# Shorter start of the first graph layer and shorter hand-over to the second: split first selectors, reordered index, row and register loads, last-tile clamp

A Trainium2 kernel in raw Bass, reviewed for correctness before it was run.

## The reference

~~~python
import numpy as np
import jax
import jax.numpy as jnp
def _softmax(x, axis=-1):
    return jax.nn.softmax(x, axis=axis)
def _gelu(x):
    return jax.nn.gelu(x, approximate=True)
def _silu(x):
    return jax.nn.silu(x)
def _sigmoid(x):
    return jax.nn.sigmoid(x)
def _layernorm(x, axis=-1, eps=1e-05):
    m = jnp.mean(x, axis=axis, keepdims=True)
    v = jnp.var(x, axis=axis, keepdims=True)
    return (x - m) / jnp.sqrt(v + eps)
def _scatter_add(tgt, idx, src, axis=0):
    return tgt.at[idx].add(src)
def _segment_sum(src, seg, n):
    return jax.ops.segment_sum(src, seg, n)
kernel_name = 'mk_gnn_ffn_d1_gnn_r8_ff7541'
def setup_inputs(seed: int=0):
    np.random.seed(seed)
    _w = jnp.asarray
    def _rec_inputs():
        import jax
        import jax.numpy as jnp
        _gk = jax.random.key(seed)
        x = -8.776e-05 + 1 * jax.random.normal(jax.random.fold_in(_gk, 1), (1250, 512), jnp.float32)
        _s = jax.random.randint(jax.random.fold_in(_gk, 2), (20000,), 0, 1250, jnp.int32)
        _d = jax.random.randint(jax.random.fold_in(_gk, 3), (20000,), 0, 1250, jnp.int32)
        _loop = jnp.arange(1250, dtype=jnp.int32)
        src = jnp.concatenate([_s, _d, _loop])
        dst = jnp.concatenate([_d, _s, _loop])
        _o = jnp.argsort(dst, stable=True)
        src = src[_o]
        dst = dst[_o]
        return (x, src, dst)
    x, src, dst = _rec_inputs()
    def _L0_gnn_setup():
        import jax, jax.numpy as jnp
        import numpy as np
        N, E, D = (1250, 20000, 512)
        def _graph_conv_max(x, src, dst, W_rel, b, W_root):
            agg = jax.ops.segment_max(x[src], dst, num_segments=N)
            agg = jnp.where(jnp.isfinite(agg), agg, 0.0)
            return agg @ W_rel.T + b + x @ W_root.T
        key = jax.random.key(seed)
        ks = jax.random.split(key, 8)
        x = jax.random.normal(ks[0], (N, D), dtype=jnp.float32)
        edge_index = jax.random.randint(ks[1], (2, E), 0, N, dtype=jnp.int64)
        s = 1.0 / np.sqrt(D)
        W1_rel = jax.random.uniform(ks[2], (D, D), jnp.float32, -s, s)
        b1 = jax.random.uniform(ks[3], (D,), jnp.float32, -s, s)
        W1_root = jax.random.uniform(ks[4], (D, D), jnp.float32, -s, s)
        W2_rel = jax.random.uniform(ks[5], (D, D), jnp.float32, -s, s)
        b2 = jax.random.uniform(ks[6], (D,), jnp.float32, -s, s)
        W2_root = jax.random.uniform(ks[7], (D, D), jnp.float32, -s, s)
        return {'x': x, 'edge_index': edge_index, 'W1_rel': W1_rel, 'b1': b1, 'W1_root': W1_root, 'W2_rel': W2_rel, 'b2': b2, 'W2_root': W2_root}
    _L0_gnn_all = _L0_gnn_setup()
    _L0_gnn_in = {k: v for k, v in _L0_gnn_all.items() if k in ('W1_rel', 'b1', 'W1_root', 'W2_rel', 'b2', 'W2_root')}
    del _L0_gnn_all
    def _L0_ffn_setup():
        import jax, jax.numpy as jnp
        import numpy as np
        B, T, D = (4, 1024, 512)
        E, F, CAP = (8, 256, 512)
        key = jax.random.key(seed)
        ks = jax.random.split(key, 6)
        s = 0.02
        return {'x': jax.random.normal(ks[0], (B, T, D), dtype=jnp.float32), 'Wr': jax.random.normal(ks[1], (D, E), dtype=jnp.float32) * s, 'W1': jax.random.normal(ks[2], (E, D, F), dtype=jnp.float32) * s, 'b1': jax.random.normal(ks[3], (E, F), dtype=jnp.float32) * s, 'W2': jax.random.normal(ks[4], (E, F, D), dtype=jnp.float32) * s, 'b2': jax.random.normal(ks[5], (E, D), dtype=jnp.float32) * s}
    _L0_ffn_all = _L0_ffn_setup()
    _L0_ffn_in = {k: v for k, v in _L0_ffn_all.items() if k in ('Wr', 'W1', 'b1', 'W2', 'b2')}
    del _L0_ffn_all
    return {'x': x, 'src': src, 'dst': dst, 'L0_gnn_W1_rel': _L0_gnn_in['W1_rel'], 'L0_gnn_b1': _L0_gnn_in['b1'], 'L0_gnn_W1_root': _L0_gnn_in['W1_root'], 'L0_gnn_W2_rel': _L0_gnn_in['W2_rel'], 'L0_gnn_b2': _L0_gnn_in['b2'], 'L0_gnn_W2_root': _L0_gnn_in['W2_root'], 'L0_ffn_Wr': _L0_ffn_in['Wr'], 'L0_ffn_W1': _L0_ffn_in['W1'], 'L0_ffn_b1': _L0_ffn_in['b1'], 'L0_ffn_W2': _L0_ffn_in['W2'], 'L0_ffn_b2': _L0_ffn_in['b2']}
def reference(x, src, dst, L0_gnn_W1_rel, L0_gnn_b1, L0_gnn_W1_root, L0_gnn_W2_rel, L0_gnn_b2, L0_gnn_W2_root, L0_ffn_Wr, L0_ffn_W1, L0_ffn_b1, L0_ffn_W2, L0_ffn_b2):
    import jax
    import jax.numpy as jnp
    def _L0_gnn_ref(x, edge_index, W1_rel, b1, W1_root, W2_rel, b2, W2_root):
        import jax, jax.numpy as jnp
        import numpy as np
        N, E, D = (1250, 20000, 512)
        def _graph_conv_max(x, src, dst, W_rel, b, W_root):
            agg = jax.ops.segment_max(x[src], dst, num_segments=N)
            agg = jnp.where(jnp.isfinite(agg), agg, 0.0)
            return agg @ W_rel.T + b + x @ W_root.T
        src, dst = (edge_index[0], edge_index[1])
        h = jax.nn.relu(_graph_conv_max(x, src, dst, W1_rel, b1, W1_root))
        h = jax.nn.relu(_graph_conv_max(h, src, dst, W2_rel, b2, W2_root))
        return h
    def _L0_ffn_ref(x, Wr, W1, b1, W2, b2):
        import jax, jax.numpy as jnp
        import numpy as np
        B, T, D = (4, 1024, 512)
        E, F, CAP = (8, 256, 512)
        Bb, Tt, Dd = x.shape
        N = Bb * Tt
        C = min(CAP, N)
        x_flat = x.reshape(N, Dd)
        logits = x_flat @ Wr
        probs = jax.nn.softmax(logits, axis=0)
        vals, idx = jax.lax.top_k(probs.T, C)
        selected = x_flat[idx]
        h = jax.nn.gelu(jnp.einsum('ecd,edf->ecf', selected, W1) + b1[:, None, :], approximate=False)
        out_e = jnp.einsum('ecf,efd->ecd', h, W2) + b2[:, None, :]
        weighted = vals[..., None] * out_e
        output = jnp.zeros_like(x_flat).at[idx.reshape(-1)].add(weighted.reshape(-1, Dd))
        return output.reshape(Bb, Tt, Dd)
    edge_index = jnp.stack([src, dst])
    x = x + _L0_gnn_ref(_layernorm(x, axis=-1), edge_index, L0_gnn_W1_rel, L0_gnn_b1, L0_gnn_W1_root, L0_gnn_W2_rel, L0_gnn_b2, L0_gnn_W2_root)
    x = x + _L0_ffn_ref(_layernorm(x, axis=-1)[None], L0_ffn_Wr, L0_ffn_W1, L0_ffn_b1, L0_ffn_W2, L0_ffn_b2)[0]
    return x
_drawn_inputs = setup_inputs
def setup_inputs(seed=0):
    import zlib
    import numpy as np
    out = dict(_drawn_inputs(seed))
    spreads = {}
    factors = {'L0_gnn_b1': 6.703,
     'L0_gnn_b2': 3.95,
     'L0_ffn_Wr': 8.0,
     'L0_ffn_W1': 8.0,
     'L0_ffn_b1': 64.0,
     'L0_ffn_W2': 8.0,
     'L0_ffn_b2': 64.0}
    for name, (base, spread) in spreads.items():
        noise = np.random.default_rng([zlib.crc32(name.encode()), seed]).standard_normal(out[name].shape)
        drawn = base * np.exp(spread * noise) if base else spread * noise
        out[name] = jnp.asarray(drawn.astype(out[name].dtype))
    for name, factor in factors.items():
        out[name] = (out[name] * factor).astype(out[name].dtype)
    return out
~~~

## The kernel before

This version passed the check below.

Parts that the change does not touch are left out, as marked.

~~~python
import concourse.bass as bass
from concourse import mybir
from contextlib import ExitStack
import itertools
F32, I32, BF16 = mybir.dt.float32, mybir.dt.int32, mybir.dt.bfloat16
ALU, ACT, AX = mybir.AluOpType, mybir.ActivationFunctionType, mybir.AxisListType
P = 128
N, E, D = 1250, 41250, 512
C = D // P
NX, F = 8, 256
FC = F // P
CAP = 512
NQ = -(-N // P)
NS = NQ * P
LIGHT = N - (NQ - 1) * P
SHADOW = P - LIGHT
DROWS = 125
DLEN = E // DROWS
SLOTS = 12
MAXR = 64
FLYING = 3
LW = MAXR + 8
RUN = LW
ZERO = N
TROWS = N + 1 + P
BIG = 3.4028235e38
TOP = 3.3895313892515355e38
EPS = 1e-5
PAIR = 2
SUBS = SLOTS // PAIR
LAP = 2 * SUBS
SPANS = ((0, LIGHT), (P, NS))
SHIFTS = (28, 24, 20, 16, 12, 8, 4, 0)
NEWTON = 3
RSQRT = 4 + 2 * NEWTON
J = P // NX
NC = 10
CN = N // NC
KP = 2
TC = NC * KP
PAIRS = TC // 2
LCAP = 40
LPAD = LCAP + 16
FIXED = 5
MINP = 2 * (FIXED + 1)
NEG = -3e38
PARTS = ((0, 112), (112, CN))
HPARTS = ((0, 1), (1, 2), (2, 4), (4, 6), (6, 8), (8, NC))
HGROUP = [i for i, (lo, hi) in enumerate(HPARTS) for _ in range(lo, hi)]
HEAVY = 3
GROUPS = ((0, 4), (4, 8), (8, NQ))
FIRST = 2
DOWN = 5
class Chain:
    def __init__(self, eng, sem):
        self.eng, self.sem, self.n = eng, sem, 0
    def do(self, ins):
        ins.then_inc(self.sem, 1)
        self.n += 1
        return self.n
    def link(self, ins):
        n = self.do(ins)
        self.eng.wait_ge(self.sem, n)
        return n
def build(nc, x, src, dst, w1_rel, b1, w1_root, w2_rel, b2, w2_root, wr, fw1, fb1, fw2, fb2, out):
    with ExitStack() as ctx:
        def sb(name, shape, dt=F32):
            return ctx.enter_context(nc.sbuf_tensor(name, shape, dt))
        def ps(name, shape, dt=F32):
            return ctx.enter_context(nc.psum_tensor(name, shape, dt))
        def sem(name):
            return ctx.enter_context(nc.semaphore(name))
        def dram(name, shape, dt=F32):
            return nc.dram_tensor(name, shape, dt, kind="Internal").ap()
# ... lines 75 to 109 left out
        LT = sb("LT", [P, NS])
# ... lines 111 to 211 left out
        th, Tv, ti = sb("th", [P, 1], I32), sb("Tv", [P, 1], I32), sb("ti", [P, 1], I32)
        thf, Cv = sb("thf", [P, 1]), sb("Cv", [P, 1])
        cn = sb("cn", [P, 1])
        wtok = sb("wtok", [P, NQ, NX])
        prow = ps("prow", [P, 3 * 512])
        pt0, pt1, pg = (prow[:, 512 * i:512 * i + 512] for i in range(3))
        pp = [ps("pp0", [P, 2, 512]), ps("pp1", [P, 2, 512])]
        ph, po = ([pp[i][:, u, :] for u in range(2)] for i in range(2))
        pl = ps("pl", [P, 512])
        names = """x dst small dnx gt gfree gedge gmax edge general w fw fw2 tab src dstf rec recs xs
            ready done fin rT rTe aT aTe gn h sc xin x2 xn nT nTe lg lge xns bn rc ra b2s hc hh hr hm hl nmx exp
            apart_s warm apart_g apart_v out add neg bits bias pairs pa merge mask
            li gr xt xte hb ge ob oe du dg dd dy xo bp wy""".split()
        S = {n: sem("s_" + n) for n in names}
        s_gather = [[sem(f"s_gather{l}_{j}") for j in range(LAP)] for l in range(2)]
        s_ic = [[sem(f"s_ic{l}_{b}") for b in range(2)] for l in range(2)]
        s_sel, s_hot = ([sem(f"{n}{u}") for u in range(2)] for n in ("s_sel", "s_hot"))
        s_rows = [sem(f"s_rows{q}") for q in range(NQ)]
        s_run = [sem(f"s_run{q}") for q in range(NQ)]
        s_hx = [sem(f"s_hx{i}") for i in range(len(HPARTS))]
        s_w1 = [sem(f"s_w1_{e}") for e in range(NX)]
        s_rowsin = [sem(f"s_rowsin{i}") for i in range(3)]
        v, a, t, g, s = nc.vector, nc.scalar, nc.tensor, nc.gpsimd, nc.sync
        cv, ca, ct, cg = (Chain(e, sem(n)) for e, n in ((v, "c_vec"), (a, "c_act"), (t, "c_pe"), (g, "c_pool")))
        def after(eng, chain, n):
# ... lines 237 to 290 left out
        zeros = zrow.bitcast(BF16).unsqueeze(1)
        a.dma_start(hot[CN:CN + 1, :, 0, :], negrow.unsqueeze(1).to_broadcast([1, NC, D])).then_inc(S["neg"], 16)
        a.dma_start(hot[CN:CN + 1, :, 1:3, :].rearrange("p c w d -> p c (w d)"), zeros.to_broadcast([1, NC, 2 * D]))\
            .then_inc(S["neg"], 16)
        for r in range(CN + 1, P):
            a.dma_start(hot[r:r + 1, :, :, :].rearrange("p c w d -> p (c w d)").rearrange("p (i d) -> p i d", d=2 * D),
                        zeros.to_broadcast([1, 3 * NC // 2, 2 * D])).then_inc(S["neg"], 16)
        after(a, cg, n_ident)
        n_nident = ca.do(a.activation(nident[:, :], ident[:, :], ACT.Copy, scale=-1.0))
# ... lines 300 to 309 left out
        HQ = NQ // 2
        xc = x.rearrange("(c p) d -> p c d", p=CN)
        for lo, hi in PARTS:
            s.dma_start(big_x[lo:hi, 0:HQ, :], xc[lo:hi, 0:HQ, :]).then_inc(S["x"], 16)
        s.wait_ge(s_rows[NQ - 1], 16)
        for lo, hi in PARTS:
            s.dma_start(big_x[lo:hi, HQ:NQ, :], xc[lo:hi, HQ:NQ, :]).then_inc(S["x"], 16)
        for i, w in enumerate((w1_rel, w1_root, w2_rel, w2_root)):
            s.dma_start(wraw[:, i, :, :], w.rearrange("(c p) i -> p c i", p=P)).then_inc(S["w"], 16)
# ... lines 319 to 333 left out
        for q in range(NQ):
            if q == NQ - 1:
                g.wait_ge(S["small"], 64)
            g.indirect_dma_start(big_rows[:, q, :], None, dstf,
                                 bass.IndirectOffsetOnAxis(rowi[:, q:q + 1], 0)).then_inc(s_rows[q], 16)
        cg.do(g.memset(ones3[:, :], 1.0))
        cg.link(g.tensor_copy(bparts[0], brow))
# ... lines 341 to 343 left out
        for i in range(3):
            g.dma_start(bias3[i:i + 1, :, :], bparts[i]).then_inc(S["bias"], 16)
        for q in range(NQ):
            v.wait_ge(s_rows[q], 16)
# ... lines 348 to 412 left out
        for i, first in enumerate((2, 1, 0)):
            s.dma_start(recs[:, 1 + 3 * i:4 + 3 * i, :], ranked[:, first:NQ - 1:3, :]).then_inc(S["recs"], 16)
        s.dma_start(k0i[:, :], recd[N - SHADOW - 1:N - SHADOW, 2:3].to_broadcast([P, 1])).then_inc(S["recs"], 16)
        after(a, cg, n_neg)
        after(a, cv, n_mean)
# ... lines 418 to 488 left out
        for q in range(NQ):
            g.indirect_dma_start(runs[:, q, :], None, srcp,
                                 bass.IndirectOffsetOnAxis(starti[:, q:q + 1], 1)).then_inc(s_run[q], 16)
        def input_rows(qs):
            for q in qs:
                g.indirect_dma_start(xs[q], None, x, bass.IndirectOffsetOnAxis(nodei[:, q:q + 1], 0)).then_inc(S["xin"], 16)
        def first_rows(qs):
            for q in qs:
                g.indirect_dma_start(own_row[q], None, tab1,
                                     bass.IndirectOffsetOnAxis(nodei[:, q:q + 1], 0)).then_inc(S["xs"], 16)
        cv.do(v.memset(half3[:, :], 1.5))
        cv.link(v.tensor_scalar(k0s[:, :], shm[:, :], 2.0, -1.0, ALU.mult, ALU.add))
        cv.link(v.tensor_scalar(cap[:, :], k0s[:, :], BIG, None, ALU.mult))
        after(v, cg, n_iota)
        cv.do(v.tensor_copy(pcol[:, :], jji[:, :]))
        n_npcol = cv.do(v.tensor_scalar(npcol[:, :], jji[:, :], -1.0, None, ALU.mult))
        cv.do(v.tensor_scalar(pos[:, :], sdeg[:, :], 0.0, None, ALU.is_gt))
        n_nodei = cv.do(v.tensor_copy(nodei[:, :], node[:, :]))
        after(g, cv, n_nodei)
        input_rows(range(HQ, NQ))
        g.wait_ge(S["tab"], n_tab)
        first_rows(range(HQ, NQ))
        cv.link(v.tensor_tensor(within[:, :, :], kio.unsqueeze(1).to_broadcast([P, NQ, RUN]),
                                scnt[:, :].unsqueeze(2).to_broadcast([P, NQ, RUN]), ALU.is_lt))
        cv.link(v.tensor_copy(nodef[:, :], node[:, :]))
        cv.link(v.tensor_scalar(k0s[:, :], pcol[:, :], float(ZERO + 1), None, ALU.add))
        cv.link(v.tensor_tensor(k0s[:, :], k0s[:, :], nodef[:, 0:1], ALU.subtract))
        cv.link(v.tensor_scalar(k0s[:, :], k0s[:, :], shm[:, :], None, ALU.mult))
        cv.link(v.tensor_tensor(nodef[:, 0:1], nodef[:, 0:1], k0s[:, :], ALU.add))
        n_nodeo = cv.do(v.tensor_copy(nodeo[:, :], nodef[:, :]))
        cv.do(v.memset(left[:, :, :], 0.0))
        for lo, hi in ((0, HQ), (HQ, NQ)):
# ... lines 521 to 575 left out
        def sorted_left(qs):
            n = {q: n_taken for q in qs}
            for it in range(LCAP // 8):
# ... lines 579 to 581 left out
                if it + 1 < LCAP // 8:
                    for q in qs:
                        after(v, cv, n[q])
                        n[q] = cv.do(v.match_replace(out=rest_of[:, q, :], in_to_replace=left[:, q, 8 * it:8 * it + 8],
                                                     in_values=rest_of[:, q, :], imm_value=0.0))
        def differences(lo, hi):
            after(v, cv, cv.n)
            cv.link(v.tensor_tensor(ldiff[:, lo:hi, :], left[:, lo:hi, :],
# ... lines 590 to 603 left out
        n_starts = ct.do(t.matmul(pl[0:1, 32:32 + 2 * NQ + 1], nmax[:, 1:2], tri[:, :], start=True, stop=True))
        for h in range(2):
            n_tt = ct.do(t.transpose(po[1][0:NQ * TC // 2, h * P:h * P + P],
                                     tloc[:, h * NQ // 2:(h + 1) * NQ // 2, :].rearrange("p q k -> p (q k)"), ident[:, :]))
        low(NC - 1)
        after(a, ct, n_tt)
        n_bits = ca.do(a.activation(tbits[0:NQ * TC // 2, :, :], po[1][0:NQ * TC // 2, 0:2 * P].rearrange("p (h m) -> p h m", h=2),
                                    ACT.Copy))
        after(a, ca, n_bits)
        for h in range(2):
            a.dma_start(ttd.rearrange("(h q) (k m) -> h (q k) m", h=2, m=P)[h, :, :], tbits[0:NQ * TC // 2, h, :])\
                .then_inc(S["bits"], 16)
        after(g, ca, n_low[NC - 1])
        first_rows(range(0, HQ))
        def selectors(q):
            a.dma_start(sel[q % 2].rearrange("p k m -> p (k m)"), ttd[q:q + 1, :].to_broadcast([P, TC * P]))\
                .then_inc(s_sel[q % 2], 16)
        def one_hot(q, u):
            a.wait_ge(s_sel[u], q // 2 * 16 + 16)
            a.activation(sel[u], sel[u], ACT.Abs, bias=npcol[:, :]).then_inc(s_hot[u], 1)
            a.wait_ge(s_hot[u], q // 2 * 2 + 1)
            a.activation(sel[u], sel[u], ACT.Relu, bias=ones[:, 0:1], scale=-1.0).then_inc(s_hot[u], 1)
        a.wait_ge(S["bits"], 32)
        selectors(0)
        cv.link(v.scalar_tensor_tensor(fb2_[:, :], fbk[:, :], float(-ZERO), pos[:, :], ALU.add, ALU.mult))
        cv.link(v.scalar_tensor_tensor(fb2_[:, :], fb2_[:, :], float(ZERO), node[:, :], ALU.add, ALU.subtract))
        cv.link(v.scalar_tensor_tensor(fb2_[:, :], fb2_[:, :], good[:, :], node[:, :], ALU.mult, ALU.add))
        cv.link(v.tensor_scalar(fbk[:, :], fb2_[:, :], 1.0, None, ALU.add))
        after(v, ct, n_starts)
        cv.do(v.tensor_scalar(meta1[:, 0:NQ + 1], pl[0:1, 32:32 + NQ + 1], 0.5, None, ALU.mult))
        n_meta1 = cv.do(v.tensor_scalar(meta1[:, NQ + 1:], pl[0:1, 33 + NQ:33 + 2 * NQ], 0.5, -float(FIXED - 3),
                                        ALU.mult, ALU.add))
        after(v, ct, n_wraw)
        n_lists_first = differences(0, FIRST)
        after(v, cv, n_meta1)
        n_meta = cv.link(v.scalar_tensor_tensor(both1[:, :], meta1[:, 0:NQ], 64.0, meta1[:, NQ + 1:], ALU.mult, ALU.add))
        sorted_left(range(FIRST, NQ))
        n_lists = differences(FIRST, NQ)
        after(a, cv, n_meta1)
        starts1 = [a.value_load(meta1[0:1, q:q + 1], min_val=0, max_val=(NQ - 1) * LCAP // 2) * 2 for q in range(NQ)]
        after(a, cv, n_npcol)
        n_idx1s = {}
        for q in range(NQ):
            if q == 0:
                after(a, cv, n_lists_first)
            if q == FIRST:
                selectors(1)
                one_hot(0, 0)
                after(a, cv, n_lists)
            n_idx1 = n_idx1s[q] = ca.do(a.activation(idx1[:, bass.ds(starts1[q], LPAD)], ldiff[:, q, :], ACT.Identity,
                                        bias=fb2_[:, q:q + 1], scale=good[:, :]))
            after(a, ca, n_idx1)
        one_hot(1, 1)
        after(g, ct, ct.n)
        v.wait_ge(S["tab"], n_tab)
        v.wait_ge(S["src"], 32)
        after(t, cv, n_meta)
        after(t, ca, n_low[NC - 1])
        t.wait_ge(S["neg"], 64)
        t.wait_ge(S["bias"], 48)
        v.sem_inc(S["done"], SUBS)
        g.sem_inc(S["ready"], FLYING)
        tables = (tab1, tab2[0:N + 1, :])
        tabc = tab2[0:N, :].rearrange("(c p) d -> p c d", p=CN)
        for l in range(2):
# ... lines 669 to 702 left out
            if l:
                for i, (c0, c1) in enumerate(HPARTS):
                    for lo, hi in PARTS:
                        s.dma_start(stage[lo:hi, c0:c1, :], tabc[lo:hi, c0:c1, :]).then_inc(s_hx[i], 16)
            def landed(n, j):
                s.wait_ge(s_gather[l][j], n)
# ... lines 709 to 714 left out
                        if l == 0:
                            after(s, ca, n_idx1)
                        load_indices(i + 1, j // SUBS)
            n = s.snap(n_pairs_s // LAP * 32 + 32)
            for j in range(LAP - 1):
                with s.If(n_pairs_s % LAP > j):
                    landed(n, j)
            with s.Fori(0, 1):
                s.sem_inc(S["apart_s"], 1)
            g.wait_ge(S["general"], l + 1)
            if l == 0:
                after(g, ca, n_idx1s[FIRST - 1])
                n_pairs = g.value_load(meta1[0:1, NQ:NQ + 1], min_val=NQ * MINP // 2, max_val=NQ * LCAP // 2)
            base_g = n_pairs if l else 0
            def gathers(i, j):
                b, h = j // SUBS, j % SUBS
                g.wait_ge(S["done"], base_g + i * LAP + (j + 1))
                g.sem_inc(S["apart_g"], 1)
                g.wait_ge(S["ready"], base_g + i * LAP + (j + 1))
                g.sem_inc(S["apart_g"], 1)
                if h == 0:
                    g.wait_ge(s_ic[l][b], i * 16 + 16)
                    g.sem_inc(S["apart_g"], 1)
                for k in range(PAIR):
                    g.indirect_dma_start(ring[:, h * PAIR + k, :], None, tables[l],
# ... lines 740 to 742 left out
                for j in range(LAP):
                    gathers(i, j)
            for j in range(LAP - 1):
                with g.If(n_pairs % LAP > j):
                    gathers(n_pairs // LAP, j)
            with g.Fori(0, 1):
                g.sem_inc(S["apart_g"], 1)
            if l == 0:
                for q in range(NQ):
                    g.wait_ge(S["hc"], q + 1)
                    g.indirect_dma_start(tab2, bass.IndirectOffsetOnAxis(nodeo[:, q:q + 1], 0), stage[:, q, :], None)\
                        .then_inc(S["sc"], 16)
                    if q == NQ - 2:
                        input_rows(range(0, HQ))
            good_v = v.value_load(goodi[0:1, 0:1], min_val=0, max_val=1)
            with v.If(good_v == 0):
                if l == 0:
                    v.wait_ge(S["bits"], 32)
                    after(v, ca, n_idx1)
                v.wait_ge(S["gt"], 32 * l + 16)
                v.memset(maxima, -BIG).then_inc(S["gmax"], 1)
                v.wait_ge(S["gmax"], 3 * l + 1)
                v.sem_inc(S["gfree"], 1)
                with v.Fori(0, DROWS) as r:
                    v.wait_ge(S["gedge"], r * 32 + (DROWS * 32 * l + 32))
# ... lines 768 to 782 left out
            def pe_pair(k, j):
                v.wait_ge(S["pairs"], k * PAIRS + (j + 1))
                v.wait_ge(S["pa"], k * PAIRS + j)
                v.tensor_tensor(acc[:, :, :], acc[:, :, :], pp[j % 2][:, :, :], ALU.max).then_inc(S["pa"], 1)
            def in_ring(slot):
                return ring.rearrange("p (h a) d -> p h a d", a=2)[:, bass.ds(slot % SUBS, 1), :, :]\
                    .rearrange("p h a d -> p (h a) d")
            def pool_pair(slot):
                v.wait_ge(S["ready"], first_pair + slot + (FLYING + 1))
                v.wait_ge(S["done"], first_pair + slot + SUBS)
                v.tensor_tensor(accg, accg, in_ring(slot), ALU.max).then_inc(S["done"], 1)
            def first_three(k, lo):
                v.wait_ge(S["ready"], first_pair + lo + (FLYING + 1))
                v.wait_ge(S["pairs"], k * PAIRS + 1)
                v.tensor_tensor(acc[:, :, :], in_ring(lo), pp[0][:, :, :], ALU.max).then_inc(S["pa"], 1)
                v.wait_ge(S["pa"], k * PAIRS + 1)
                v.sem_inc(S["apart_v"], 1)
                if k % NQ == HEAVY:
                    v.wait_ge(S["ready"], first_pair + lo + (FLYING + 2))
                    v.wait_ge(S["done"], first_pair + lo + SUBS)
                    v.scalar_tensor_tensor(accg, carry[:, :].unsqueeze(1).to_broadcast([P, 2, D]), cap[:, :],
                                           in_ring(lo + 1), ALU.min, ALU.max).then_inc(S["done"], 2)
                    pool_pair(lo + 2)
                else:
                    v.wait_ge(S["ready"], first_pair + lo + (FLYING + 3))
                    v.wait_ge(S["done"], first_pair + lo + SUBS)
                    v.tensor_tensor(accg, in_ring(lo + 1), in_ring(lo + 2), ALU.max).then_inc(S["done"], 3)
            def clamp(q):
                v.wait_ge(S["h"], q + 1)
                v.tensor_scalar(stage[:, q, :], own_row[q], TOP, None, ALU.min).then_inc(S["hc"], 1)
            def rest(c):
                v.wait_ge(S["hh"], c + 1)
                v.tensor_tensor(stage[0:CN, c, :], stage[0:CN, c, :], hot[0:CN, c, 0, :], ALU.subtract).then_inc(S["hr"], 1)
            def lowest(c):
                v.wait_ge(S["hm"], c + 1)
                v.tensor_tensor(hot[0:CN, c, 2, :], stage[0:CN, c, :], hot[0:CN, c, 1, :], ALU.subtract).then_inc(S["hl"], 1)
            def add_and_moments(q):
                v.wait_ge(S["gn"], NQ + q + 1)
                v.scalar_tensor_tensor(xs[q], pg, 0.0, xs[q], ALU.max, ALU.add).then_inc(S["x2"], 1)
                v.wait_ge(S["x2"], q + 1)
                v.bn_stats(st2[:, :], xs[q]).then_inc(S["bn"], 1)
                v.wait_ge(S["bn"], 2 * q + 1)
                v.sem_inc(S["apart_v"], 1)
# ... lines 826 to 846 left out
            def merge(k):
# ... lines 848 to 850 left out
                if l:
                    v.scalar_tensor_tensor(acc[:, :, :], accg, BIG, acc[:, :, :], ALU.min, ALU.max).then_inc(S["merge"], 1)
                else:
                    v.tensor_tensor(acc[:, :, :], acc[:, :, :], accg, ALU.max).then_inc(S["merge"], 1)
                v.wait_ge(S["merge"], NQ + 2 * q + 1 if l else q + 1)
                if k:
                    v.wait_ge(S["aT"], k)
                if l == 0:
                    v.tensor_tensor(agg[:, :], acc[:, 0, :], acc[:, 1, :], ALU.max).then_inc(S["fin"], 1)
                    if q == 0:
                        v.wait_ge(S["fin"], 1)
                        cv.link(v.tensor_copy(carry[:, :], agg[:, :]))
                else:
                    v.tensor_tensor(acc[:, 0, :], acc[:, 0, :], acc[:, 1, :], ALU.max).then_inc(S["merge"], 1)
                    v.wait_ge(S["merge"], NQ + 2 * q + 2)
                    v.scalar_tensor_tensor(agg[:, :], acc[:, 0, :], TOP, acc[:, 0, :], ALU.is_lt, ALU.mult)\
# ... lines 867 to 869 left out
            def vec_tile(k):
# ... lines 871 to 890 left out
                        pe_pair(k, j)
                        if j == 6:
                            with v.Fori(3, m) as i:
                                pool_pair(lo + i)
                        if j == 7:
                            pool_pair(lo + m)
                        if j == 8:
                            pool_pair(lo + m + 1)
                else:
                    first_three(k, lo)
                    pe_pair(k, 1)
                    pe_pair(k, 2)
                    if l:
                        add_and_moments(q - 1)
                        pe_pair(k, 3)
                        guess(q - 1)
                    else:
                        pe_pair(k, 3)
                    pe_pair(k, 4)
                    if l == 0 and q:
                        clamp(q - 1)
                    pe_pair(k, 5)
                    with v.Fori(3, m) as i:
                        pool_pair(lo + i)
                    pe_pair(k, 6)
# ... lines 916 to 923 left out
            if l:
                v.wait_ge(S["fin"], NQ)
                v.wait_ge(S["gn"], NQ)
                cv.link(v.tensor_scalar(key[:, :], node[:, :], -1.0 / 4096, 2047.0 / 4096, ALU.mult, ALU.add))
                n_diag = cv.do(spread(key[:, :], iddiag))
                cv.do(v.tensor_copy(vals[:, :, :, 0], pcol[:, :].unsqueeze(1).to_broadcast([P, NQ, NX])))
                cv.do(v.tensor_copy(vals[:, :, :, 1], qcol[:, :].unsqueeze(2).to_broadcast([P, NQ, NX])))
                cv.do(v.tensor_scalar(nhi, nodei[:, :], 5, None, ALU.logical_shift_right))
                cv.link(v.tensor_scalar(nlo, nodei[:, :], 31, None, ALU.bitwise_and))
                cv.do(v.tensor_copy(vals[:, :, :, 2], nhi.unsqueeze(2).to_broadcast([P, NQ, NX])))
                cv.do(v.tensor_copy(vals[:, :, :, 3], nlo.unsqueeze(2).to_broadcast([P, NQ, NX])))
                v.wait_ge(S["xin"], 16 * NQ)
            for q in range(NQ):
                vec_tile(l * NQ + q)
            if l == 0:
                clamp(NQ - 1)
            else:
                cv.link(v.tensor_scalar(j15[:, :], jji[:, :], J - 1, None, ALU.bitwise_and))
                cv.do(v.tensor_copy(jf[:, :], j15[:, :]))
                for k, sh in enumerate(SHIFTS):
                    if k:
                        cv.do(v.tensor_scalar(jsh[:, k:k + 1], j15[:, :], sh, None, ALU.logical_shift_left))
                    else:
                        cv.do(v.tensor_scalar(jsh[:, 0:1], j15[:, :], 7, sh, ALU.bitwise_and, ALU.logical_shift_left))
                cv.link(v.tensor_scalar(ti[:, :], jji[:, :], 4, 1, ALU.logical_shift_right, ALU.bitwise_and))
                cv.link(v.tensor_copy(thf[:, :], ti[:, :]))
                cv.link(v.tensor_scalar(same[:, :], c32i[:, :], thf[:, :], None, ALU.is_equal))
                cv.link(v.memset(Tv[:, :], 0))
# ... lines 952 to 955 left out
                normalize(NQ - 1)
            def four(dst_bank, in_, event):
                for c in range(C):
                    ins = t.transpose(dst_bank[:, c * P:c * P + P], in_[:, c * P:c * P + P], ident[:, :])
                ins.then_inc(S[event], 1)
            def root(k):
                if k == 0:
                    t.wait_ge(S["xs"], 16 * NQ)
                if k:
                    t.wait_ge(S["rTe"], k)
                if k >= NQ:
                    t.wait_ge(S["h"], k - NQ + 1)
                four(pt0, own_row[k % NQ], "rT")
            def root_product(k, cs):
                if cs[0] == 0:
                    t.wait_ge(S["rTe"], k + 1)
                    if k:
                        t.wait_ge(S["h"] if k <= NQ else S["x2"], k if k <= NQ else k - NQ)
                    t.matmul(pg, ones3[:, :], bias3[:, l, :], start=True, stop=False)
                for c in cs:
                    t.matmul(pg, rootT[:, c, :], wroot[l][:, c, :], start=False, stop=False)
            def neighbours(k):
                t.wait_ge(S["fin"], k + 1)
                four(pt1, agg, "aT")
            def neighbours_product(k, cs=range(C)):
                if cs[0] == 0:
                    t.wait_ge(S["aTe"], k + 1)
                for c in cs:
                    ins = t.matmul(pg, aggT[:, c, :], wrel[l][:, c, :], start=False, stop=c == C - 1)
                if cs[-1] == C - 1:
                    ins.then_inc(S["gn"], 1)
            def turn_rows(q):
                t.wait_ge(S["xn"], q + 1)
                four(pt0, xin, "nT")
            def logits(q):
                t.wait_ge(S["nTe"], q + 1)
                for c in range(C):
                    ins = t.matmul(pl[:, 0:P], wrx[:, c, :, :].rearrange("p e j -> p (e j)"), own_row[q][:, c * P:c * P + P],
                                   start=c == 0, stop=c == C - 1)
                ins.then_inc(S["lg"], 1)
            def pairs(k, js):
                u = k % 2
                for j in js:
                    if j == 0:
                        t.wait_ge(s_hot[u], k // 2 * 2 + 2)
                    if j > 1 or k:
                        t.wait_ge(S["pa"], k * PAIRS + (j - 1))
                    if k == NQ:
                        t.wait_ge(S["hl"], j + 1)
                    for i in range(KP):
                        for w in range(3):
                            ins = t.matmul(pp[j % 2][:, i, :], sel[u][:, j * KP + i, :], hot[:, j, w, :],
                                           start=w == 0, stop=w == 2)
                    ins.then_inc(S["pairs"], 1)
            def pe_tile(k):
                q = k % NQ
# ... lines 1012 to 1036 left out
            def next_selectors(k):
                a.wait_ge(S["pairs"], k * PAIRS + PAIRS)
                a.dma_start(sel[k % 2].rearrange("p k m -> p (k m)"),
                            ttd[(k + 2) % NQ:(k + 2) % NQ + 1, :].to_broadcast([P, TC * P])).then_inc(s_sel[k % 2], 16)
            def own_rows(k):
                a.wait_ge(S["rT"], k + 1)
# ... lines 1043 to 1046 left out
            def hidden_rows(q):
                a.wait_ge(S["gn"], q + 1)
                a.activation(own_row[q], pg, ACT.Relu).then_inc(S["h"], 1)
            def middles():
                def high(c):
                    a.wait_ge(s_hx[HGROUP[c]], 32)
                    a.activation(hot[0:CN, c, 0, :], stage[0:CN, c, :], ACT.Copy).then_inc(S["hh"], 1)
                def middle_part(c):
                    a.wait_ge(S["hr"], c + 1)
                    a.activation(hot[0:CN, c, 1, :], stage[0:CN, c, :], ACT.Copy).then_inc(S["hm"], 1)
                high(0)
                high(1)
# ... lines 1059 to 1062 left out
            def refine(q):
                a.wait_ge(S["rc"], 4 * q + 4)
                n = 3 * NEWTON * q + 2 * q
                for i in range(NEWTON):
                    a.activation(rvb[:, :], rs2[:, :], ACT.Square).then_inc(S["ra"], 1)
                    a.wait_ge(S["ra"], n + 3 * i + 1)
                    a.activation(rvb[:, :], rvb[:, :], ACT.Identity, bias=half3[:, :], scale=rva[:, :]).then_inc(S["ra"], 1)
                    a.wait_ge(S["ra"], n + 3 * i + 2)
                    a.activation(rs2[:, :], rs2[:, :], ACT.Copy, scale=rvb[:, :]).then_inc(S["ra"], 1)
                    a.wait_ge(S["ra"], n + 3 * i + 3)
                n += 3 * NEWTON
                a.activation(nm2[:, :], mv2[:, 0:1], ACT.Copy, scale=rs2[:, :]).then_inc(S["ra"], 1)
                a.wait_ge(S["ra"], n + 1)
                a.activation(nm2[:, :], nm2[:, :], ACT.Copy, scale=-1.0).then_inc(S["ra"], 1)
                a.wait_ge(S["ra"], n + 2)
                if q:
                    a.wait_ge(S["nT"], q)
                    a.wait_ge(S["xns"], 16 * q)
                a.activation(xin[:, :], xs[q], ACT.Identity, bias=nm2[:, :], scale=rs2[:, :]).then_inc(S["xn"], 1)
            def turned(q):
                a.wait_ge(S["xn"], q + 1)
# ... lines 1084 to 1136 left out
        def dense_up(k):
            f, (lo, hi) = halves[k][0], GROUPS[halves[k][1]]
            bank = (ph[0], ph[1], po[0], po[1])[k % 4]
            if k >= 4:
                t.wait_ge(S["dg"], k - 3)
            for c in range(C):
                ins = t.matmul(bank[:, 0:(hi - lo) * P].rearrange("p (q m) -> p q m", m=P),
                               w1s[:, 0, c, f * P:f * P + P], turned_rows[:, lo:hi, c, :], start=c == 0, stop=c == C - 1)
            ins.then_inc(S["du"], 1)
        def dense_gelu(k):
            f, (lo, hi) = halves[k][0], GROUPS[halves[k][1]]
            bank = (ph[0], ph[1], po[0], po[1])[k % 4]
            a.wait_ge(S["du"], k + 1)
            a.activation(slots[f][:, lo * P:hi * P], bank[:, 0:(hi - lo) * P], ACT.Gelu, bias=b1c[:, f:f + 1])\
                .then_inc(S["dg"], 1)
        def dense_down(q):
            bank = (po[0], po[1], ph[0], ph[1])[q % 4]
            if q == 0:
                t.wait_ge(S["dg"], len(halves))
                t.wait_ge(S["fw"], 16)
            if q >= 4:
                t.wait_ge(S["dy"], q - 3)
            for f in range(FC):
                ins = t.matmul(bank, slots[f][:, q * P:q * P + P], w2s[:, 0, f, :], start=f == 0, stop=f == FC - 1)
            ins.then_inc(S["dd"], 1)
        def dense_rows(q):
            bank = (po[0], po[1], ph[0], ph[1])[q % 4]
            a.wait_ge(S["dd"], q + 1)
            a.activation(dense_y[:, q, :], bank, ACT.Copy).then_inc(S["dy"], 1)
        t.wait_ge(s_w1[0], 16)
        after(t, ca, n_b1c)
# ... lines 1168 to 1181 left out
        s.dma_start(b2_of[0:P:J, :], fb2).then_inc(S["b2s"], 16)
        s.wait_ge(S["wy"], NQ)
        for e in range(3, NX):
            s.dma_start(w1s[:, e, :, :], fw1[e, :, :].rearrange("(c p) f -> p c f", p=P)).then_inc(s_w1[e], 16)
        g.wait_ge(S["gn"], NQ)
        cg.link(g.memset(tri_f, 1.0))
        select(tri_f, ALU.is_gt, 0, [[1, P]], -1, 0.0)
# ... lines 1189 to 1192 left out
        def out_rows(q):
            m = P if q else LIGHT
            g.wait_ge(S["xo"], q + 1)
            g.indirect_dma_start(out, bass.IndirectOffsetOnAxis(nodei[0:m, q:q + 1], 0), xs[q][0:m, :], None)\
                .then_inc(S["out"], 16)
# ... lines 1198 to 1234 left out
        n_mask = cv.do(v.tensor_scalar(row_m, row_j, Cv[:, :], None, ALU.is_ge))
        def columns(bank, row, of):
            for q in range(NQ):
                n = ct.do(t.matmul(bank[:, q * NX:q * NX + NX], row[:, q * P:q * P + P], of, start=True, stop=True))
# ... lines 1239 to 1281 left out
        def bias_rows(q):
            if q == 0:
                t.wait_ge(S["b2s"], 16)
                after(t, cv, n_wrow)
                t.wait_ge(S["dy"], NQ)
            if q >= 2:
                t.wait_ge(S["xo"], q - 1)
            t.matmul(pp[1][:, q % 2, :], LT[:, q * P:q * P + P], b2_of, start=True, stop=True).then_inc(S["bp"], 1)
        def weigh_dense(q):
            v.wait_ge(S["dy"], q + 1)
            v.scalar_tensor_tensor(xs[q], dense_y[:, q, :], wtok[:, q, 0:1], xs[q], ALU.mult, ALU.add).then_inc(S["wy"], 1)
            v.wait_ge(S["wy"], q + 1)
            v.wait_ge(S["bp"], q + 1)
            v.tensor_tensor(xs[q], xs[q], pp[1][:, q % 2, :], ALU.add).then_inc(S["xo"], 1)
        n_listed, n_list, n_read, n_lists_of = {}, {}, {}, {}
        sums = [m[:, P:P + 28] for m in (pg, pl)]
# ... lines 1298 to 1319 left out
        def evacuate_rows(i):
            for b in range(4):
                v.wait_ge(S["xt"], 4 * i + b + 1)
                v.tensor_copy(rowsT[i % 2][:, :, b * P:b * P + P], (pt0, pt1)[b % 2].rearrange("p (c m) -> p c m", c=C))\
                    .then_inc(S["xte"], 1)
        def turn(i):
            t.wait_ge(s_rowsin[i % 3], 64 * (i // 3) + 64)
            for b in range(4):
                if 4 * i + b >= 2:
                    t.wait_ge(S["xte"], 4 * i + b - 1)
                four((pt0, pt1)[b % 2], rows_e[i % 3][b], "xt")
        def up(i):
# ... lines 1332 to 1415 left out
NAMES = ["x", "src", "dst", "L0_gnn_W1_rel", "L0_gnn_b1", "L0_gnn_W1_root", "L0_gnn_W2_rel", "L0_gnn_b2",
         "L0_gnn_W2_root", "L0_ffn_Wr", "L0_ffn_W1", "L0_ffn_b1", "L0_ffn_W2", "L0_ffn_b2"]
def kernel(**inputs):
# ... lines 1419 to 1423 left out
    for name in NAMES:
        a = np.ascontiguousarray(inputs[name])
        arrays[f"in_{name}"] = a
        args.append(nc.dram_tensor(f"in_{name}", a.shape, mybir.dt.from_np(a.dtype), kind="ExternalInput").ap())
    out = nc.dram_tensor("out_0", (N, D), F32, kind="ExternalOutput").ap()
# ... lines 1429 to 1431 left out
~~~

## The change

The change lets the first layer begin sooner and shortens the turn into the second layer. The one-hot selectors of tile 0 are loaded and built in two halves so that TensorE can start on the first five chunks. The pair count is loaded into its GpSimd register earlier, and the second and third ring pairs of tile 0 wait until two more PE pairs have been merged. The upper half of the input rows is fetched during the scatter of layer 0, and the last tile's clamp takes its values straight from the PSUM product instead of from ScalarE's ReLU output.

~~~diff
--- before.py
+++ after.py
@@ -49,8 +49,9 @@
 HGROUP = [i for i, (lo, hi) in enumerate(HPARTS) for _ in range(lo, hi)]
 HEAVY = 3
 GROUPS = ((0, 4), (4, 8), (8, NQ))
 FIRST = 2
+EARLY, LATE = range(0, NC // 2), range(NC // 2, NC)
 DOWN = 5
 class Chain:
     def __init__(self, eng, sem):
         self.eng, self.sem, self.n = eng, sem, 0
@@ -220,9 +221,9 @@
         pl = ps("pl", [P, 512])
         names = """x dst small dnx gt gfree gedge gmax edge general w fw fw2 tab src dstf rec recs xs
             ready done fin rT rTe aT aTe gn h sc xin x2 xn nT nTe lg lge xns bn rc ra b2s hc hh hr hm hl nmx exp
             apart_s warm apart_g apart_v out add neg bits bias pairs pa merge mask
-            li gr xt xte hb ge ob oe du dg dd dy xo bp wy""".split()
+            li gr xt xte hb ge ob oe du dg dd dy xo bp wy sh oh""".split()
         S = {n: sem("s_" + n) for n in names}
         s_gather = [[sem(f"s_gather{l}_{j}") for j in range(LAP)] for l in range(2)]
         s_ic = [[sem(f"s_ic{l}_{b}") for b in range(2)] for l in range(2)]
         s_sel, s_hot = ([sem(f"{n}{u}") for u in range(2)] for n in ("s_sel", "s_hot"))
@@ -504,9 +505,8 @@
         n_npcol = cv.do(v.tensor_scalar(npcol[:, :], jji[:, :], -1.0, None, ALU.mult))
         cv.do(v.tensor_scalar(pos[:, :], sdeg[:, :], 0.0, None, ALU.is_gt))
         n_nodei = cv.do(v.tensor_copy(nodei[:, :], node[:, :]))
         after(g, cv, n_nodei)
-        input_rows(range(HQ, NQ))
         g.wait_ge(S["tab"], n_tab)
         first_rows(range(HQ, NQ))
         cv.link(v.tensor_tensor(within[:, :, :], kio.unsqueeze(1).to_broadcast([P, NQ, RUN]),
                                 scnt[:, :].unsqueeze(2).to_broadcast([P, NQ, RUN]), ALU.is_lt))
@@ -612,20 +612,28 @@
         after(a, ca, n_bits)
         for h in range(2):
             a.dma_start(ttd.rearrange("(h q) (k m) -> h (q k) m", h=2, m=P)[h, :, :], tbits[0:NQ * TC // 2, h, :])\
                 .then_inc(S["bits"], 16)
-        after(g, ca, n_low[NC - 1])
-        first_rows(range(0, HQ))
         def selectors(q):
             a.dma_start(sel[q % 2].rearrange("p k m -> p (k m)"), ttd[q:q + 1, :].to_broadcast([P, TC * P]))\
                 .then_inc(s_sel[q % 2], 16)
         def one_hot(q, u):
             a.wait_ge(s_sel[u], q // 2 * 16 + 16)
             a.activation(sel[u], sel[u], ACT.Abs, bias=npcol[:, :]).then_inc(s_hot[u], 1)
             a.wait_ge(s_hot[u], q // 2 * 2 + 1)
             a.activation(sel[u], sel[u], ACT.Relu, bias=ones[:, 0:1], scale=-1.0).then_inc(s_hot[u], 1)
-        a.wait_ge(S["bits"], 32)
-        selectors(0)
+        def selected(chunks):
+            lo, hi = chunks[0] * KP, (chunks[-1] + 1) * KP
+            return sel[0][:, lo:hi, :], ttd[0:1, lo * P:hi * P].to_broadcast([P, (hi - lo) * P])
+        def selectors_of_first(chunks, event):
+            columns, packed = selected(chunks)
+            a.dma_start(columns.rearrange("p k m -> p (k m)"), packed).then_inc(event, 16)
+        def one_hot_of_first(chunks, event, made):
+            columns, _ = selected(chunks)
+            a.wait_ge(event, 16)
+            a.activation(columns, columns, ACT.Abs, bias=npcol[:, :]).then_inc(made, 1)
+            a.wait_ge(made, 1)
+            a.activation(columns, columns, ACT.Relu, bias=ones[:, 0:1], scale=-1.0).then_inc(made, 1)
         cv.link(v.scalar_tensor_tensor(fb2_[:, :], fbk[:, :], float(-ZERO), pos[:, :], ALU.add, ALU.mult))
         cv.link(v.scalar_tensor_tensor(fb2_[:, :], fb2_[:, :], float(ZERO), node[:, :], ALU.add, ALU.subtract))
         cv.link(v.scalar_tensor_tensor(fb2_[:, :], fb2_[:, :], good[:, :], node[:, :], ALU.mult, ALU.add))
         cv.link(v.tensor_scalar(fbk[:, :], fb2_[:, :], 1.0, None, ALU.add))
@@ -638,22 +646,37 @@
         after(v, cv, n_meta1)
         n_meta = cv.link(v.scalar_tensor_tensor(both1[:, :], meta1[:, 0:NQ], 64.0, meta1[:, NQ + 1:], ALU.mult, ALU.add))
         sorted_left(range(FIRST, NQ))
         n_lists = differences(FIRST, NQ)
+        after(g, cv, n_meta1)
+        n_pairs = g.value_load(meta1[0:1, NQ:NQ + 1], min_val=NQ * MINP // 2, max_val=NQ * LCAP // 2)
+        after(g, ca, n_low[NC - 1])
+        first_rows(range(0, HQ))
+        n_idx1s = {}
+        def index_columns(q, at):
+            n_idx1s[q] = ca.do(a.activation(idx1[:, at], ldiff[:, q, :], ACT.Identity, bias=fb2_[:, q:q + 1],
+                                            scale=good[:, :]))
+            after(a, ca, n_idx1s[q])
+        def start_of(q):
+            return a.value_load(meta1[0:1, q:q + 1], min_val=0, max_val=(NQ - 1) * LCAP // 2) * 2
         after(a, cv, n_meta1)
-        starts1 = [a.value_load(meta1[0:1, q:q + 1], min_val=0, max_val=(NQ - 1) * LCAP // 2) * 2 for q in range(NQ)]
+        starts1 = {1: start_of(1)}
+        after(a, cv, n_lists_first)
+        index_columns(0, slice(0, LPAD))
+        index_columns(1, bass.ds(starts1[1], LPAD))
+        a.wait_ge(S["bits"], 32)
+        selectors_of_first(EARLY, S["sh"])
+        selectors_of_first(LATE, s_sel[0])
+        for q in range(FIRST, NQ):
+            starts1[q] = start_of(q)
         after(a, cv, n_npcol)
-        n_idx1s = {}
-        for q in range(NQ):
-            if q == 0:
-                after(a, cv, n_lists_first)
-            if q == FIRST:
-                selectors(1)
-                one_hot(0, 0)
-                after(a, cv, n_lists)
-            n_idx1 = n_idx1s[q] = ca.do(a.activation(idx1[:, bass.ds(starts1[q], LPAD)], ldiff[:, q, :], ACT.Identity,
-                                        bias=fb2_[:, q:q + 1], scale=good[:, :]))
-            after(a, ca, n_idx1)
+        one_hot_of_first(EARLY, S["sh"], S["oh"])
+        one_hot_of_first(LATE, s_sel[0], s_hot[0])
+        selectors(1)
+        after(a, cv, n_lists)
+        for q in range(FIRST, NQ):
+            index_columns(q, bass.ds(starts1[q], LPAD))
+        n_idx1 = n_idx1s[NQ - 1]
         one_hot(1, 1)
         after(g, ct, ct.n)
         v.wait_ge(S["tab"], n_tab)
         v.wait_ge(S["src"], 32)
@@ -723,9 +746,8 @@
                 s.sem_inc(S["apart_s"], 1)
             g.wait_ge(S["general"], l + 1)
             if l == 0:
                 after(g, ca, n_idx1s[FIRST - 1])
-                n_pairs = g.value_load(meta1[0:1, NQ:NQ + 1], min_val=NQ * MINP // 2, max_val=NQ * LCAP // 2)
             base_g = n_pairs if l else 0
             def gathers(i, j):
                 b, h = j // SUBS, j % SUBS
                 g.wait_ge(S["done"], base_g + i * LAP + (j + 1))
@@ -751,8 +773,10 @@
                 for q in range(NQ):
                     g.wait_ge(S["hc"], q + 1)
                     g.indirect_dma_start(tab2, bass.IndirectOffsetOnAxis(nodeo[:, q:q + 1], 0), stage[:, q, :], None)\
                         .then_inc(S["sc"], 16)
+                    if q == NQ - 3:
+                        input_rows(range(HQ, NQ))
                     if q == NQ - 2:
                         input_rows(range(0, HQ))
             good_v = v.value_load(goodi[0:1, 0:1], min_val=0, max_val=1)
             with v.If(good_v == 0):
@@ -796,8 +820,11 @@
                 v.wait_ge(S["pairs"], k * PAIRS + 1)
                 v.tensor_tensor(acc[:, :, :], in_ring(lo), pp[0][:, :, :], ALU.max).then_inc(S["pa"], 1)
                 v.wait_ge(S["pa"], k * PAIRS + 1)
                 v.sem_inc(S["apart_v"], 1)
+                if k:
+                    second_and_third(k, lo)
+            def second_and_third(k, lo):
                 if k % NQ == HEAVY:
                     v.wait_ge(S["ready"], first_pair + lo + (FLYING + 2))
                     v.wait_ge(S["done"], first_pair + lo + SUBS)
                     v.scalar_tensor_tensor(accg, carry[:, :].unsqueeze(1).to_broadcast([P, 2, D]), cap[:, :],
@@ -809,8 +836,11 @@
                     v.tensor_tensor(accg, in_ring(lo + 1), in_ring(lo + 2), ALU.max).then_inc(S["done"], 3)
             def clamp(q):
                 v.wait_ge(S["h"], q + 1)
                 v.tensor_scalar(stage[:, q, :], own_row[q], TOP, None, ALU.min).then_inc(S["hc"], 1)
+            def clamp_last(q):
+                v.wait_ge(S["gn"], q + 1)
+                v.tensor_scalar(stage[:, q, :], pg, 0.0, TOP, ALU.max, ALU.min).then_inc(S["hc"], 1)
             def rest(c):
                 v.wait_ge(S["hh"], c + 1)
                 v.tensor_tensor(stage[0:CN, c, :], stage[0:CN, c, :], hot[0:CN, c, 0, :], ALU.subtract).then_inc(S["hr"], 1)
             def lowest(c):
@@ -899,8 +929,10 @@
                 else:
                     first_three(k, lo)
                     pe_pair(k, 1)
                     pe_pair(k, 2)
+                    if k == 0:
+                        second_and_third(k, lo)
                     if l:
                         add_and_moments(q - 1)
                         pe_pair(k, 3)
                         guess(q - 1)
@@ -935,9 +967,9 @@
                 v.wait_ge(S["xin"], 16 * NQ)
             for q in range(NQ):
                 vec_tile(l * NQ + q)
             if l == 0:
-                clamp(NQ - 1)
+                clamp_last(NQ - 1)
             else:
                 cv.link(v.tensor_scalar(j15[:, :], jji[:, :], J - 1, None, ALU.bitwise_and))
                 cv.do(v.tensor_copy(jf[:, :], j15[:, :]))
                 for k, sh in enumerate(SHIFTS):
@@ -970,8 +1002,10 @@
                 if cs[0] == 0:
                     t.wait_ge(S["rTe"], k + 1)
                     if k:
                         t.wait_ge(S["h"] if k <= NQ else S["x2"], k if k <= NQ else k - NQ)
+                    if k == NQ:
+                        t.wait_ge(S["hc"], NQ)
                     t.matmul(pg, ones3[:, :], bias3[:, l, :], start=True, stop=False)
                 for c in cs:
                     t.matmul(pg, rootT[:, c, :], wroot[l][:, c, :], start=False, stop=False)
             def neighbours(k):
@@ -995,9 +1029,11 @@
                 ins.then_inc(S["lg"], 1)
             def pairs(k, js):
                 u = k % 2
                 for j in js:
-                    if j == 0:
+                    if k == 0 and j == EARLY[0]:
+                        t.wait_ge(S["oh"], 2)
+                    if j == (LATE[0] if k == 0 else 0):
                         t.wait_ge(s_hot[u], k // 2 * 2 + 2)
                     if j > 1 or k:
                         t.wait_ge(S["pa"], k * PAIRS + (j - 1))
                     if k == NQ:
~~~

## The check

The check is the build for the chip, then a run in the instruction-level simulator with its race detector on. The run must end, and the outputs must be finite and agree with the reference within bounds. The ways it can end:

A. it passes
B. a data race: two accesses to the same memory (SBUF, PSUM or DRAM) that nothing orders, a PSUM bank conflict among them
C. a semaphore race: a wait that different increments can meet, or an increment or clear that is not ordered with a wait and can change what the wait sees
D. deadlock or hang: instructions wait on each other for ever, whether the build finds the cycle, the simulator stops, or the run times out
E. NaN or inf turns up in an output or on the way
F. wrong values: finite, but they differ from the reference by more than the check allows
G. a read of memory that was never written or still holds another tile's data, or an access out of bounds
H. the build refuses the kernel: no space, an operand or instruction that the hardware rules do not allow, or a check of the builder such as low-precision accumulation
I. the chip stops the program with an error

## The review, before the run

**PSUM bank `pg` at the end of layer 0 (highest risk).** `clamp(NQ - 1)` waited on `S["h"]`, so VectorE read `own_row[9]` in SBUF after ScalarE had finished. `clamp_last` instead does `v.wait_ge(S["gn"], q + 1)` and reads `pg`.

ScalarE's `hidden_rows(9)` waits on the same event, `a.wait_ge(S["gn"], q + 1)`, and also reads all of `pg`. With q = 9 both wait for gn ≥ 10, and the one matmul increment releases both. No semaphore stands between the two reads.

- The write before them is ordered by gn.
- The write after them is ordered: `root_product(NQ)` waits for h ≥ 10 and for the new hc ≥ 10.
- The two reads share one 2 KiB bank on all four quadrants. The Trainium skill's PSUM page says that ScalarE and VectorE may not access one bank and quadrant at the same time, reads against reads included.

The visible tile-loop code gives `pg` one reader per layer: ScalarE in layer 0, VectorE in layer 1. No line closes this suspicion. What stays open is whether the detector counts two reads as a bank conflict.

**Split selectors.** EARLY covers columns 0–9 of `sel[0]` and LATE covers 10–19.
- The EARLY DMA brings `sh` to 16 and its two activations bring `oh` to 2.
- LATE brings `s_sel[0]` to 16 and `s_hot[0]` to 2, the totals the old code left. `one_hot(2, 0)` still waits for 32 and 3.
- PE waits for oh ≥ 2 at j = 0 and for `s_hot[0]` ≥ 2 at j = 5. Chunk j reads columns 2j and 2j+1, so each wait covers its half.
- The refill in `next_selectors(0)` waits for pairs ≥ 10, which follows both halves. Safe.

**Index columns.** Tile 0 now uses `slice(0, LPAD)`. The `meta1` starts appear to be exclusive prefix sums, so its start is 0. Writes stay in ascending order, each followed by `after(a, ca, n_idx1s[q])`, so an overlapping tail is overwritten as before. Two tiles give at least 24 columns, which is one lap of 12 pairs. `n_idx1` is still the last tile's count. `starts1` has lost key 0; no visible line reads it.

**`n_pairs` earlier.** `after(g, cv, n_meta1)` orders the load after the write of `meta1`. Nothing that produces `n_meta1` visibly needs the later `first_rows(range(0, HQ))`, so no cycle appears. `S["xs"]` still totals 160.

**Input rows later.** `xin` still reaches 160, and VectorE waits for `16 * NQ` before layer 1 uses `xs`. The upper half was live from the early load until then, so a later write should meet no other user. An omitted partial wait on `xin` would be the only danger.

**`second_and_third` at tile 0.** `done` starts at 6, so gathers 0–5 need no release. The moved operation waits for ready ≥ 6 and done ≥ 6, then raises done to 9. `pool_pair(3)` waits for exactly 9. `pe_pair(0, 1)` and `pe_pair(0, 2)` depend only on PE and `pa`. The `if k:` test keeps the other tiles unchanged. No hang and no double use of `accg`.

**hc and deadlock.** Nine in-loop clamps give 9, and `clamp_last` gives 10. PE's new wait comes after `neighbours_product(9)`, the only PE work that `clamp_last` still needs. No cycle.

**Numerics and operands.** `min(max(pg, 0), TOP)` equals the clamp of the ReLU. VectorE takes one PSUM input and writes SBUF, which is legal.

Least trust: the simultaneous ScalarE and VectorE reads of `pg` after gn = 10.

A 42%, B 46%, C 2%, D 4%, E 1%, F 2%, G 1%, H 1%, I 1%
Forecast: B

## The result

The version failed with a data race.

~~~text
RaceCondition: Single-core race (core 0)
WRITE(mem) without proper synchronization with prior op READ(mem) that updates s_bits to 16, but this WRITE only waited on s_bits >= 0. Both are SDMA packets (numbered per (queue, engine) ring, over the whole run, in the order their producers registered them): prior is packets on HWDGE queue of Activation (qActDynamicHW) engines 0,1,2,3,4,5,6,7,8,9 (#13 on engine 0); current is packets on SWDGE queue 0 (qPoolDynamic) engines 0,1,2,3,4,5,6,7,8,9,10,11,12,13,14,15 (#50 on engine 0): different DMA queues, and nothing but a waited semaphore orders packets across queues. Remedy: wait the earlier DM [cut]
Prior Instruction I-1058 : ACT DMACopy wait:S[c_act]>=66 out=[dt.bfloat16@ttd_set:[[128, 100], [1, 128]]] in=[dt.bfloat16@mem_set+7360:[[32768, 100], [1, 128]]] queue=qActDynamicHW mode=Copy oob_is_err=True cce_op=AluOpType.bypass single_packet=False ant_dge_precooked=True  update:S[s_bits]+=16
Current Instruction I-1773 :  PL DMACopy out=[dt.float32@mem_set+3584:[[16384, 128], [1, 512]]] in=[dt.float32@tab1_set:[[512, 1251], [1, 512]], dt.int32@ic_set+7:[[24, 128], [1, 1]], R[Pool_last_index_1771]] queue=qPoolDynamic mode=Copy oob_is_err=True cce_op=AluOpType.bypass single_packet=False ant_dge_precooked=False  update:S[s_gather0_3]+=16
~~~

## The repair

A later version passed the same check. Against the failing version:

~~~diff
--- before.py
+++ after.py
@@ -741,18 +741,19 @@
             n = s.snap(n_pairs_s // LAP * 32 + 32)
             for j in range(LAP - 1):
                 with s.If(n_pairs_s % LAP > j):
                     landed(n, j)
             with s.Fori(0, 1):
                 s.sem_inc(S["apart_s"], 1)
             g.wait_ge(S["general"], l + 1)
             if l == 0:
                 after(g, ca, n_idx1s[FIRST - 1])
+                g.wait_ge(S["bits"], 32)
             base_g = n_pairs if l else 0
             def gathers(i, j):
                 b, h = j // SUBS, j % SUBS
                 g.wait_ge(S["done"], base_g + i * LAP + (j + 1))
                 g.sem_inc(S["apart_g"], 1)
                 g.wait_ge(S["ready"], base_g + i * LAP + (j + 1))
                 g.sem_inc(S["apart_g"], 1)
                 if h == 0:
                     g.wait_ge(s_ic[l][b], i * 16 + 16)
@@ -997,20 +998,18 @@
                     t.wait_ge(S["rTe"], k)
                 if k >= NQ:
                     t.wait_ge(S["h"], k - NQ + 1)
                 four(pt0, own_row[k % NQ], "rT")
             def root_product(k, cs):
                 if cs[0] == 0:
                     t.wait_ge(S["rTe"], k + 1)
                     if k:
                         t.wait_ge(S["h"] if k <= NQ else S["x2"], k if k <= NQ else k - NQ)
-                    if k == NQ:
-                        t.wait_ge(S["hc"], NQ)
                     t.matmul(pg, ones3[:, :], bias3[:, l, :], start=True, stop=False)
                 for c in cs:
                     t.matmul(pg, rootT[:, c, :], wroot[l][:, c, :], start=False, stop=False)
             def neighbours(k):
                 t.wait_ge(S["fin"], k + 1)
                 four(pt1, agg, "aT")
             def neighbours_product(k, cs=range(C)):
                 if cs[0] == 0:
                     t.wait_ge(S["aTe"], k + 1)
@@ -1076,18 +1075,20 @@
                             ttd[(k + 2) % NQ:(k + 2) % NQ + 1, :].to_broadcast([P, TC * P])).then_inc(s_sel[k % 2], 16)
             def own_rows(k):
                 a.wait_ge(S["rT"], k + 1)
                 a.activation(rootT[:, :, :].rearrange("p c m -> p (c m)"), pt0, ACT.Copy).then_inc(S["rTe"], 1)
             def aggregate(k):
                 a.wait_ge(S["aT"], k + 1)
                 a.activation(aggT[:, :, :].rearrange("p c m -> p (c m)"), pt1, ACT.Copy).then_inc(S["aTe"], 1)
             def hidden_rows(q):
                 a.wait_ge(S["gn"], q + 1)
+                if q == NQ - 1:
+                    a.wait_ge(S["hc"], NQ)
                 a.activation(own_row[q], pg, ACT.Relu).then_inc(S["h"], 1)
             def middles():
                 def high(c):
                     a.wait_ge(s_hx[HGROUP[c]], 32)
                     a.activation(hot[0:CN, c, 0, :], stage[0:CN, c, :], ACT.Copy).then_inc(S["hh"], 1)
                 def middle_part(c):
                     a.wait_ge(S["hr"], c + 1)
                     a.activation(hot[0:CN, c, 1, :], stage[0:CN, c, :], ACT.Copy).then_inc(S["hm"], 1)
                 high(0)
~~~

## Which parts matter

Each of these was run through the same check:

- only the part of the repair at lines 750 to 750 (from `base_g = n_pairs if l else 0`) of the failing version: failed with a data race ("PsumBankConflict: PSUM bank conflict (core 0): Activation READ(prow) and the earlier DVE READ(prow) both use PSUM bank 2, partitions 0-31, and nothing orders them: the earlier instruction is DVE instruction #593 and engine Activation is only synchronized with DVE instructions through #592. Two engines may not access one 2048-byte PSUM bank within the same 32-partition quadrant at the same time, reads included and whether or not their bytes overlap (here partitions 0-127 on DVE and 0-127 on Activation): the bank is one single-ported RAM per partition and ")
- only the part of the repair at lines 1006 to 1007 (from `if k == NQ:`) of the failing version: failed with a data race, as before
- only the part of the repair at lines 1085 to 1085 (from `a.activation(own_row[q], pg, ACT.Relu).then_inc(S["h"], 1)`) of the failing version: failed with a data race, as before
- the repair without its part at lines 750 to 750 (from `base_g = n_pairs if l else 0`) of the failing version: failed with a data race, as before
- the repair without its part at lines 1006 to 1007 (from `if k == NQ:`) of the failing version: passed the check
- the repair without its part at lines 1085 to 1085 (from `a.activation(own_row[q], pg, ACT.Relu).then_inc(S["h"], 1)`) of the failing version: failed with a data race ("PsumBankConflict: PSUM bank conflict (core 0): Activation READ(prow) and the earlier DVE READ(prow) both use PSUM bank 2, partitions 0-31, and nothing orders them: the earlier instruction is DVE instruction #593 and engine Activation is only synchronized with DVE instructions through #592. Two engines may not access one 2048-byte PSUM bank within the same 32-partition quadrant at the same time, reads included and whether or not their bytes overlap (here partitions 0-127 on DVE and 0-127 on Activation): the bank is one single-ported RAM per partition and ")

## Why

**The reported race.** The earlier operation is I-1058, an Activation DMA that writes `ttd` and raises `s_bits`. It is the h = 0 trip of the loop that copies `tbits[0:NQ * TC // 2, h, :]` to DRAM: its output starts at `ttd_set` offset 0 and covers 100 rows (10 · 20 / 2). It reads `mem_set+7360` in bfloat16, which is bytes 14720 to 14975 of each partition.

The later operation is I-1773, a GpSimd gather from `tab1` that raises `s_gather0_3`, so l = 0 and j = 3. It writes `mem_set+3584` in float32, which is bytes 14336 to 16383. That is 7 · 512 elements, matching `ring[:, h * PAIR + k, :]` with h = 3, k = 1. Index column 7 agrees. So the source of the `ttd` copy lies inside ring slot 7.

**What used to order them.** No printed GpSimd line waited on `bits` itself. In the earlier version Activation ran, in code order:
- `a.wait_ge(S["bits"], 32)`;
- `selectors(0)`;
- the register loads;
- the index columns of tiles 0 and 1.

GpSimd's `after(g, ca, n_idx1s[FIRST - 1])` waits for tile 1's column, so it also implied that both copies had finished.

The change puts `index_columns(0, ...)` and `index_columns(1, ...)` ahead of `a.wait_ge(S["bits"], 32)`. GpSimd's line is unchanged but no longer proves that the two copies have finished.

The other waits before this gather do not help. `done` ≥ 4 is met by the initial 6. The tool's "this WRITE only waited on s_bits >= 0" shows that `ready` ≥ 4 and the index loads carry no ordering with `bits` either.

**A second fault behind it.** `clamp_last` reads `pg` on VectorE after gn ≥ 10, and `hidden_rows(9)` reads `pg` on ScalarE after the same count. With only line 750 repaired, the check stops on this: "Activation READ(prow) and the earlier DVE READ(prow) both use PSUM bank 2".

**Which repair lines count.**
- `g.wait_ge(S["bits"], 32)` at 750 is necessary. Without it the run fails as before. The two copies add 16 each, so 32 means both have landed. This is a real order, not a silencing of the check.
- `a.wait_ge(S["hc"], NQ)` for `q == NQ - 1` at 1085 is also necessary. Without it the bank conflict is reported. Nine clamps and `clamp_last` bring `hc` to 10, so ScalarE reads `pg` only after VectorE has. `clamp_last` needs only gn, so no cycle arises.
- Removing `t.wait_ge(S["hc"], NQ)` at 1006–1007 has no effect on the result. The repair without that part passes. Once `hidden_rows(9)` waits for `hc`, TensorE's existing wait for h ≥ 10 implies it.

The smallest passing repair among the runs is therefore the two added waits.

**Not settled.** The allocation of `mem`, `ring` and `tbits` is not printed. The overlap is inferred from the offsets in the message. How close the two transfers come in time is not shown.

## On a chip

Yes for both, by the Trainium skill's pages; no chip run is shown. Its DMA page says that only a completion semaphore orders DMAs, so a gather that landed before the copy had read its source would put table rows into `ttd` and spoil the selectors, though how likely that timing is has not been shown. For the second fault, its PSUM page reports an error status and mostly wrong data when ScalarE and VectorE read one bank and quadrant together.

## The review in hindsight

The letter was right, but the first failure was not at the place the review named. The simultaneous reads of `pg` are a real fault: they appear as soon as the first race is repaired and need their own wait. The review left open whether the detector counts two reads; the run with only line 750 repaired shows that it does, in agreement with the skill's rule that the review cited.

The first race was passed over under "Index columns": "Writes stay in ascending order, each followed by `after(a, ca, n_idx1s[q])`, so an overlapping tail is overwritten as before." That examined only the order of the columns among themselves. It took for granted that a wait on a column still implied everything it had implied before.

The diff shows `a.wait_ge(S["bits"], 32)` moving from before the first two columns to after them, while GpSimd's `after(g, ca, n_idx1s[FIRST - 1])` stays. A further visible hint is the fallback path, which waits `v.wait_ge(S["bits"], 32)` before `v.memset(maxima, -BIG)`, a wait that suggests some reason besides `ttd`. The overlap of `tbits` with the ring is in lines left out, so missing the exact bytes is no fault of the review.

## What to carry to other kernels

When a producer's instructions are reordered around a wait, list every engine that waits on a later count of that producer and ask which orderings it was inheriting. A wait whose text has not changed can lose an ordering when something it used to follow is moved behind it. When a consumer switches from a copy to the PSUM original, look for another engine released by the same increment that reads the same bank, because reads against reads count as a conflict.
